# A change to a kernel

A Trainium2 kernel in Tile. Each change is traced through the code before it is run; then its result is given, and at the end why.

## The inputs

From the reference program:

~~~python
kernel_name = 'mk_metaformer_d2_conv_nchw256_62c28a'
~~~

The reference program's inputs, by name, type and shape:

~~~text
x: float32 [8, 256, 32, 32]
L0_conv_ln_w: float32 [256]
L0_conv_ln_b: float32 [256]
L0_conv_W_in: float32 [256, 1024]
L0_conv_conv_w: float32 [512, 4]
L0_conv_conv_b: float32 [512]
L0_conv_W_x: float32 [512, 48]
L0_conv_W_dt: float32 [16, 512]
L0_conv_b_dt: float32 [512]
L0_conv_A_log: float32 [512, 16]
L0_conv_Dp: float32 [512]
L0_conv_W_out: float32 [512, 256]
L0_ffn_gate_w: float32 [256, 8]
L0_ffn_gate_b: float32 [8]
L0_ffn_W1: float32 [8, 256, 512]
L0_ffn_b1: float32 [8, 512]
L0_ffn_W2: float32 [8, 512, 256]
L0_ffn_b2: float32 [8, 256]
L1_conv_w_hw: float32 [32, 1, 3, 3]
L1_conv_b_hw: float32 [32]
L1_conv_w_w: float32 [32, 1, 1, 11]
L1_conv_b_w: float32 [32]
L1_conv_w_h: float32 [32, 1, 11, 1]
L1_conv_b_h: float32 [32]
L1_conv_ln_g: float32 [32]
L1_conv_ln_b: float32 [32]
L1_conv_in_proj_w: float32 [128, 32]
L1_conv_conv1d_w: float32 [64, 1, 4]
L1_conv_conv1d_b: float32 [64]
L1_conv_x_proj_w: float32 [34, 64]
L1_conv_dt_proj_w: float32 [64, 2]
L1_conv_dt_proj_b: float32 [64]
L1_conv_A_log: float32 [64, 16]
L1_conv_D: float32 [64]
L1_conv_out_proj_w: float32 [32, 64]
L1_ffn_attention_mask: float32 [8, 1, 1, 4096]
L1_ffn_wr: float32 [256, 1]
L1_ffn_br: float32 [1]
L1_ffn_w1: float32 [256, 1024]
L1_ffn_b1: float32 [1024]
L1_ffn_w2: float32 [1024, 256]
L1_ffn_b2: float32 [256]
~~~

## The kernel

This version passes the check below. Parts that the changes do not touch are left out, as marked.

~~~python
import heapq
from contextlib import ExitStack
import concourse.bass as bass
import concourse.tile as tile
from concourse import mybir
from concourse._compat import with_exitstack
from concourse.masks import make_identity
F32 = mybir.dt.float32
BF16 = mybir.dt.bfloat16
AF = mybir.ActivationFunctionType
ALU = mybir.AluOpType
AX = mybir.AxisListType
PSUM = bass.MemoryType.PSUM
DRAM = bass.MemoryType.DRAM
P = 128
B, C, L = 8, 256, 1024
N = 512
# ... lines 18 to 20 left out
E, HE = 8, 512
# ... lines 22 to 25 left out
NB = 16
NI = NB // 2
SB = 256
# ... lines 29 to 32 left out
UNIT_AT = [16, 48, 80, 112, 144, 176, 208, 240, 272, 304, 336, 368, 400, 432, 480, 512]
PLAN = [
    dict(put=7.03, experts=(180, 8.0), combine=(398, 2.34), taps=(471, 4.1), mamba=464, assemble=(496, 1.41), ranks=503, ffn=(532, 3.84), finish=(661, 2.76)),
    dict(put=4.68, experts=(357, 7.81), combine=(505, 1.12), taps=(550, 1.2), mamba=551, assemble=(563, 2.31), ranks=626, ffn=(745, 3.84), finish=(768, 4.5)),
    dict(put=5.28, experts=(465, 5), combine=(562, 2.94), taps=(619, 4.15), mamba=643, assemble=(689, 1.88), ranks=695, ffn=(808, 1.69), finish=(862, 4.62)),
# ... lines 38 to 43 stand in the diff
TAPS_B = [(0, 0)] + [(d, 0) for d in range(-5, 6) if d]
class Ctx:
    def __init__(self, tc):
        self.tc, self.nc, self.n = tc, tc.nc, 0
    def t(self, pool, shape, tag, dt=F32, bufs=None):
        self.n += 1
        return pool.tile(list(shape), dt, tag=tag, name=f"{tag}_{self.n}", bufs=bufs)
PE, ACT, DVE, POOL, SP = "PE", "ACT", "DVE", "POOL", "SP"
ENGINES = (PE, ACT, DVE, POOL, SP)
HOP = 0.08
# ... lines 54 to 58 left out
class Buf:
    def __init__(self, pool, line=None):
        self.pool, self.v, self.slot, self.left, self.last = pool, None, None, 0, 0.0
        self.line = line
        self.writers, self.readers, self.first = [], [], (float("inf"), 0)
        pool.bufs.append(self)
    def preset(self, tile):
        self.first, self.v, self.slot = (-1, 0), tile, 0
        self.pool.free.remove((0.0, 0))
        self.pool.taken += 1
        self.pool.handed += 1
        self.pool.out += 1
class Line:
    def __init__(self):
        self.bufs = []
    def begin(self):
# ... lines 75 to 81 stand in the diff
    def has(self, n, buf):
# ... lines 83 to 95 stand in the diff
        heir, make = self.heir
        new = 100 + len(heir.got)
        heir.got[new] = lambda: make(slot)
        heir.most, heir.late = heir.most + 1, (heir.late[0], heir.late[1] + 1)
        heir.free.append((at, new))
    def start(self):
        self.bufs.sort(key=lambda b: b.first)
# ... lines 103 to 110 stand in the diff
        self.out += 1
        if buf.line is not None:
            self.queue.remove(buf)
class Step:
    def __init__(self, engine, us, prio, run, table, lat, bufs, fresh):
        self.engine, self.us, self.prio, self.run, self.table, self.lat = engine, us, prio, run, table, lat
        self.bufs, self.fresh = bufs, fresh
        self.needs, self.then, self.waits, self.end = set(), [], 0, 0.0
        self.scan, self.opens = False, None
class Flow:
    def __init__(self, table):
        self.steps, self.table, self.warm = [], table, None
    def step(self, engine, us, prio, run, reads=(), writes=(), fills=(), claims=(), table=None, lat=0.0, scan=False):
        bufs = list(dict.fromkeys([*reads, *writes, *fills, *claims]))
        fresh = list(dict.fromkeys([*writes, *fills, *claims]))
        s = Step(engine, us * (PACE if engine == PE else 1.0), prio, run, table, lat, bufs, fresh)
        for b in fresh:
            b.first = min(b.first, (prio, len(self.steps)))
        s.scan = scan
        for b in reads:
            assert b.writers or b.slot is not None, "read before it is written"
            s.needs.update(b.writers)
        for b in writes:
            s.needs.update(b.writers, b.readers)
        for b in reads:
            b.readers.append(s)
        for b in (*writes, *fills):
            b.writers.append(s)
        for b in bufs:
            b.left += 1
        self.steps.append(s)
        return s
    def dma(self, prio, kb, run, reads=(), writes=(), fills=(), claims=(), us=0.4):
        return self.step(SP, us, prio, run, reads, writes, fills, claims, lat=3.4 + kb / 250)
    def run(self):
# ... lines 146 to 153 left out
        for pool in {b.pool for s in self.steps for b in s.bufs}:
# ... lines 155 to 158 left out
        scans = [(s.prio, s.n, s) for s in self.steps if s.scan]
        heapq.heapify(scans)
        left = len(self.steps)
        def earliest(s):
            at = now[s.engine]
            for d in s.needs:
                at = max(at, d.end + ((DRAIN if d.engine == PE else 0.0) + HOP if d.engine != s.engine or d.lat else 0.0))
            taken = {}
            for b in s.fresh:
                if b.v is None:
# ... lines 169 to 175 stand in the diff
        def choose(e, limit):
            heap, seen, able = ready[e], [], []
            while heap and len(seen) < 40 and heap[0][0] <= limit:
                seen.append(heapq.heappop(heap))
                s = seen[-1][2]
                at = earliest(s)
                if at is not None:
                    switch = s.table is not None and s.table != tables[0]
# ... lines 184 to 187 left out
            for i in able:
                if i is able[0] and i[3] <= now[e] + 0.05 or i[3] + i[4] <= able[0][3] + 0.3:
                    return i[2:]
            return able[0][2:] if able else None
        while left:
# ... lines 193 to 199 left out
            ready[s.engine].remove((s.prio, s.n, s))
            heapq.heapify(ready[s.engine])
            for b in s.fresh:
                if b.v is None:
                    b.pool.take(b)
            if s.opens is not None:
                s.opens.begin()
            if s.engine == PE and self.warm is not None and at - now[PE] > 0.7:
                self.warm(int(min((at - now[PE]) / 0.3, 8)), now[PE])
            if s.engine == ACT and s.table is not None and s.table != tables[0]:
                self.table(s.table)
                tables[0] = s.table
# ... lines 212 to 219 left out
            for b in s.bufs:
                b.left -= 1
                b.last = max(b.last, s.end)
                if not b.left:
                    b.pool.back(b.last, b.slot)
# ... lines 225 to 229 left out
def layers(g, ctx, x, a, out):
    tc, nc = g.tc, g.nc
    w = ctx.enter_context(tc.tile_pool(name="w0", bufs=1))
    p = ctx.enter_context(tc.tile_pool(name="p0", bufs=1))
    def load(shape, src, tag):
        t = g.t(w, shape, tag)
        nc.sync.dma_start(t, src)
        return t
    late_loads = []
    def load_late(shape, src, tag):
# ... lines 240 to 247 stand in the diff
    nc.vector.tensor_scalar_mul(centre[:, 1], g.mean256, -1.0)
    nc.vector.tensor_tensor(centre[:, 0], g.ident, centre[:, 1], ALU.add)
    ch = load([P, NC0, 23], a["ch0"], "ch0")
    lnw = load([P, KC, 2], a["ln0"], "ln0")
# ... lines 252 to 260 left out
    fb2 = w_dt[32:33, :C]
    late_loads.append(lambda: nc.sync.dma_start(fb2, a["fb2"]))
    w_out = g.t(w, [P, NC0, 2 * P + E], "w_out")
    w_out_src = a["W_out"].rearrange("(k p) n -> p k n", p=P)
    late_loads.append(lambda: nc.sync.dma_start(w_out[:, :, :P], w_out_src[:, :, :P]))
# ... lines 266 to 272 stand in the diff
    res = g.t(w, [P, KC, P + E], "res")
    nc.vector.tensor_copy(res[:, 0, :P], g.ident)
    nc.vector.tensor_copy(res[:, 1, E:], g.ident)
    gsum = g.t(w, [P, 1, E], "gsum")
    earlier = g.t(w, [P, P], "earlier")
# ... lines 278 to 289 left out
    nc.vector.tensor_tensor_scan(count, ones[:, :NX], ones[:, :NX], -1.0, ALU.mult, ALU.add)
    turn_of = g.t(w, [P, 1, E], "turn_of")
    nc.vector.tensor_scalar(turn_of[:, 0], count[:, :E], -1.0, float(E), ALU.mult, ALU.add)
# ... lines 293 to 309 left out
    neg_a1 = g.t(w, [P, DS], "neg_a1")
# ... lines 311 to 327 left out
    tables = {"exp": "natural_log_exp_and_others"}
    def table(name):
        if name in tables:
            nc.scalar.preload_act_table_set(tables[name])
    flow = Flow(table)
    step, dma = flow.step, flow.dma
    def tiles(tag, shape, n, dt=F32, where=None, in_order=True, **kw):
        return Pool(lambda i: g.t(p if where is None else where, shape, f"{tag}{i}", dt, 1), n, in_order, **kw)
    def x_whole(i):
        return g.t(p, [P, KC * HE + FC], f"x{i}", bufs=1)
# ... lines 338 to 348 stand in the diff
        "xn": tiles("xn", [P, KC, N + 2], 1),
        "tail": tiles("tail", [P, NC0, 3], 1),
        "pre": tiles("pre", [P, 3 + N], 2),
        "xs0": tiles("xs0_", wide2, 1), "xs1": tiles("xs1_", wide2, 1),
        "sz0": tiles("sz0_", wide2, 1), "sz1": tiles("sz1_", wide2, 1),
# ... lines 354 to 356 left out
        "rows": tiles("rows", [4 * DS, N], 4, where=g.dram),
        "bc": tiles("bc", wide2, 4),
        "dbu": tiles("dbu", wide2, 6, free=shared, late=(PLAN[0]["taps"][0] - 8, 4)),
        "state": tiles("state", [P, NC0, DS], 2),
        "raw": tiles("raw", [P, N // P, E], 2),
        "mv": tiles("mv", [P, N // P, 2], 2),
        "bn": tiles("bn", [P, 2, 6], 2, in_order=False),
        "xo": tiles("xo", [P, 2, C], 3, in_order=False),
        "gx": tiles("gx", [P, NB, C], 4, where=g.dram),
# ... lines 366 to 372 left out
        "xg": tiles("xg", [P, 2, C], 2, in_order=False),
        "slots_y": tiles("slots_y", [NX * SB, C], 2, where=g.dram),
        "xb": tiles("xb", [P, 2, C], 2, in_order=False),
        "we": tiles("we", [P, KC * HE + FC], 3, in_order=False),
        "xbt": tiles("xbt", [P, KC, SB], 1, in_order=False),
        "hid": tiles("hid", [P, FC, SB], 2, in_order=False),
        "ys": tiles("ys", [P, 2, C], 2, in_order=False),
        "wdiag": tiles("wdiag", [P, 2, P], 2, in_order=False),
        "xc": tiles("xc", [P, 2, C], 3, in_order=False),
    }
    pool["x"].left_to(pool["we"], x_whole)
    for name, heir in (("xs1", "dbu"), ("dt1", "bc"), ("sz1", "bc")):
        pool[name].left_to(pool[heir], pool[name].make)
    pool["dtx1"].left_to(pool["xg"], lambda i: pool["dtx1"].make(i)[:, :, :C])
    readers = {"x": [[] for _ in slots_x], "t": [[] for _ in slots_t]}
    pool["token"] = Pool(lambda i: i, 8, in_order=False)
    pool["slots_x"] = Pool(lambda i: i, len(slots_x))
    pool["slots_t"] = Pool(lambda i: i, len(slots_t))
    def buf(name, line=None):
        b = Buf(pool[name], line)
        if line is not None:
            line.bufs.append(b)
        return b
    last_put = [False]
    def gpsimd(us, prio, run, reads=(), writes=(), fills=(), lat=0.0, scan=False):
        def go():
            last_put[0] = False
            run()
        return step(POOL, us, prio, go, reads, writes, fills, lat=lat, scan=scan)
    def banks(n=1):
        return [buf("mm") for _ in range(n)]
    still = g.t(w, [P, P], "still", BF16)
    nc.gpsimd.memset(still, 0.0)
    wide = still.unsqueeze(1).to_broadcast([P, N // P, P])
    live = [None]
    def warm(n, now):
        if live[0] is not None:
            for _ in range(n):
                nc.tensor.matmul(live[0].v[:, 0], still, wide, start=False, stop=False)
        elif pool["y"].free and pool["y"].free[0][0] < now:
            t = pool["y"].make(0)
# ... lines 414 to 418 left out
    def other_weights(prio):
# ... lines 420 to 424 left out
        dma(prio, 1500, loads, writes=[loaded], us=9.0)
# ... lines 426 to 444 left out
        def rest():
# ... lines 446 to 449 left out
            nc.vector.tensor_copy(bias1, t.v[:, 40:42])
            nc.vector.tensor_reduce(wsum1, ch1[:, COL_CONV : COL_CONV + 4], AX.X, ALU.add)
            nc.vector.scalar_tensor_tensor(
                bias1[:, 0:1], bias1[:, 0:1], wsum1, ch1[:, COL_CB : COL_CB + 1], ALU.mult, ALU.add
            )
# ... lines 455 to 461 stand in the diff
            neg_a1, ch1[:, COL_A : COL_A + DS], AF.Exp), [loaded], [weights], table="exp")
        step(DVE, 3.0, prio + 2, rest, [loaded, t, w_xm, taps1], [weights])
    def clear_slots(prio):
        zero = buf("xg")
        cols = SB * C // P
        gpsimd(0.4, prio, lambda: nc.gpsimd.memset(zero.v, 0.0), writes=[zero])
        for i in range(len(slots_x)):
            for at in range(0, NX, 4):
                m = min(4, NX - at)
                def clear(i=i, at=at, m=m):
                    to = slots_x[i].rearrange("(p r) c -> p (r c)", p=P)[:, at * cols : (at + m) * cols]
                    readers["x"][i].append(nc.sync.dma_start(
                        to.rearrange("p (m r) -> p m r", m=m),
                        zero.v.rearrange("p h c -> p (h c)").unsqueeze(1).to_broadcast([P, m, cols])).ins)
# ... lines 476 to 478 left out
        b, hf = u["b"], u["hf"]
# ... lines 480 to 485 left out
    def norm(i, prio):
        u = units[i]
        hf = u["hf"]
# ... lines 489 to 498 left out
        def rstd():
            r = sq.v[:, :N]
            nc.scalar.activation(r, var.v, AF.Ln, bias=g.eps_vim, scale=1.0 + 1e-5)
            nc.scalar.activation(r, r, AF.Exp, scale=-0.5)
        def scaled(k):
            nc.vector.scalar_tensor_tensor(xn.v[:, k, :N], xc[k].v, lnw[:, k, 0:1], sq.v[:, :N], ALU.mult, ALU.mult)
# ... lines 505 to 508 left out
        step(ACT, 1.3, prio + 1.5, rstd, [var], [sq], table="exp")
        for k in range(KC):
            step(DVE, 0.74, prio + 2, lambda k=k: scaled(k), [xc[k], sq], fills=[xn])
        def shifted():
            for k in range(KC):
                nc.gpsimd.tensor_scalar(xn.v[:, k, :N], xn.v[:, k, :N], lnw[:, k, 1:2], None, ALU.add)
        gpsimd(1.2, prio + 2.2, shifted, [], [xn])
    def project(i, cp, z, prio):
        u = units[i]
        hf = u["hf"]
        name = ("sz" if z else "xs") + str(cp)
        dst = u[name] = buf(name)
        xn = u["xn"]
        if not z and hf == 0 and cp == 0:
            u["tail"] = buf("tail")
        if z:
            for n in range(2):
                (t,) = banks()
                def gates(t=t, n=n):
                    for h in range(2):
                        at = (2 * n + h) * P
                        for k in range(KC):
                            nc.tensor.matmul(
                                t.v[:, h * C : (h + 1) * C], xn.v[:, k, at : at + P], w_z[:, k, cp * C : (cp + 1) * C],
# ... lines 533 to 540 left out
                step(ACT, 0.65, prio + 2, silu, [t], fills=[dst], table="silu")
            return
        for n in range(2):
            c = 2 * cp + n
# ... lines 545 to 551 left out
            step(ACT, 0.6, prio + n + 0.2, lambda t=t, pre=pre: nc.scalar.copy(pre.v[:, 3:], t.v), [t], fills=[pre])
# ... lines 553 to 566 left out
            step(ACT, 0.7, prio + 2, lambda n=n, tc_=tc_, c=c: nc.scalar.activation(
                dst.v[:, n], tc_.v, AF.Silu, bias=ch[:, c, COL_CB : COL_CB + 1]), [tc_], fills=[dst], table="silu")
    def rows_of(i, prio):
# ... lines 570 to 573 left out
        def product(cp):
            for c in (2 * cp, 2 * cp + 1):
                nc.tensor.matmul(t.v[: 4 * DS], w_x[:, c], u[f"xs{cp}"].v[:, c % 2], start=c == 0, stop=c == NC0 - 1)
        for cp in range(2):
            step(PE, 1.8, prio, lambda cp=cp: product(cp), [u[f"xs{cp}"]], [t], claims=[dbl])
# ... lines 579 to 585 stand in the diff
            step(PE, 0.9, prio, lambda n=n, left=left, right=right: nc.tensor.matmul(
                v[n].v, left, right(), start=True, stop=True), [made], [v[n]], claims=[*v, l, dts])
            step(ACT, 0.6, prio + 0.5, lambda n=n: nc.scalar.activation(l.v[:, n * N : (n + 1) * N], v[n].v, AF.Abs), [v[n]], fills=[l])
            if not soon:
                step(ACT, 0.6, prio + 0.6, lambda n=n: nc.scalar.activation(dts.v[:, n], v[n].v, AF.Relu), [v[n]], fills=[dts])
        step(ACT, 1.1, prio + 1, lambda: nc.scalar.activation(l.v, l.v, AF.Exp, scale=-1.0), [], [l], table="exp")
        step(ACT, 1.15, prio + 1, lambda: nc.scalar.activation(l.v, l.v, AF.Ln, bias=g.one), [], [l], table="exp")
        if soon:
            for n in range(2):
                step(DVE, 0.72, prio + 1.5, lambda n=n: nc.vector.scalar_tensor_tensor(
                    dts.v[:, n], v[n].v, 0.0, l.v[:, n * N : (n + 1) * N], ALU.max, ALU.add), [v[n], l], fills=[dts])
        else:
# ... lines 598 to 603 stand in the diff
        dbl = u["dbl"]
# ... lines 605 to 611 stand in the diff
        for k in range(N // P):
            nc.tensor.matmul(
                y.v[:, n, k * P : (k + 1) * P], src[:, k * P : (k + 1) * P], g.ident,
                start=start and k == 0, stop=stop and k == N // P - 1, is_transpose=True,
            )
    def scan_pair(prio, dts, dtxs, n, bt, ct, y, scales, initial, last, stop, paired, turned=False):
# ... lines 618 to 635 stand in the diff
        def sums():
            if stop and n == 0:
                live[0] = None
            for j in range(1 if paired else 2):
                if turned:
                    turned_onto(y, n, dbu.v[:, j], False, stop and (paired or j == 1))
                    continue
                nc.tensor.matmul(
                    y.v[:, n], g.ident, dbu.v[:, j], start=False, stop=stop and (paired or j == 1)
                )
        step(PE, (0.45 if turned else 0.9) * (1 if paired else 2), prio + 2.5, sums, [dbu], [y], scan=True)
    def start_y(y, skips, xs, prio):
        def go(n):
            nc.tensor.matmul(y.v[:, n], skips[n], xs.v[:, n], start=True, stop=False)
            if n == 0:
                live[0] = y
        for n in range(2):
            step(PE, 0.9, prio, lambda n=n: go(n), [xs], fills=[y])
    def start_turned(y, xs, cp, prio):
        own = buf("dbu")
        def scaled():
            for n in range(2):
                c = 2 * cp + n
                nc.gpsimd.tensor_scalar(own.v[:, n], xs.v[:, n], ch[:, c, COL_D : COL_D + 1], None, ALU.mult)
# ... lines 660 to 663 left out
        gpsimd(1.2, prio, scaled, [xs], [own])
        for n in range(2):
            step(PE, 0.45, prio, lambda n=n: go(n), [own], fills=[y])
    def turn_back(sz, prio):
# ... lines 668 to 673 left out
        for n in range(2):
            step(ACT, 0.6, prio + 0.2, lambda n=n: nc.scalar.copy(sz.v[:, n], t[n].v), [t[n]], [sz])
    def end_y(y, sz, prio):
        for n in range(2):
            step(DVE, 0.72, prio, lambda n=n: nc.vector.tensor_tensor(
                sz.v[:, n], sz.v[:, n], y.v[:, n], ALU.mult), [y], [sz])
    def scan_unit(i, pos):
        u = units[i]
        if u["hf"] == 0:
            u["state"] = buf("state")
        else:
            u["state"] = units[i - 1]["state"]
        state = u["state"]
        for cp in range(2):
            y = buf("y")
            start_turned(y, u[f"xs{cp}"], cp, pos + DS * cp)
            for sp in range(DS // 2):
                at = pos + DS * cp + 2 * sp
                both = buf("bc"), buf("bc")
                for j in range(2):
                    row = j * DS + 2 * sp
                    dma(at - 6, 512, lambda j=j, row=row, both=both: nc.sync.dma_start(
                        both[j].v, u["rows"].v[row : row + 2].partition_broadcast(P)), [u["rows"]], [both[j]])
                for n in range(2):
                    c = 2 * cp + n
                    scan_pair(
# ... lines 700 to 706 stand in the diff
            turn_back(u[f"sz{cp}"], pos + DS * (cp + 1) + 0.5)
    def small_rstd(mv, rstd, shift, eps, prio, made, fill):
        step(ACT, 0.5, prio, lambda: (
            nc.scalar.activation(rstd(), mv()[:, :, 1:2], AF.Ln, bias=eps),
            nc.scalar.activation(rstd(), rstd(), AF.Exp, scale=-0.5)), made, fills=fill[:1], table="exp")
        def product():
            nc.gpsimd.tensor_tensor(shift(), mv()[:, :, 0:1], rstd(), ALU.mult)
            nc.gpsimd.tensor_scalar(shift(), shift(), -1.0, None, ALU.mult)
        gpsimd(0.3, prio, product, [*made, fill[0]], fills=fill[1:])
    def tokens(i, prio):
# ... lines 717 to 725 left out
        for j in range(nb):
# ... lines 727 to 747 left out
            step(DVE, 0.17, now + 0.5, lambda po=po, j=j: nc.vector.tensor_copy(
# ... lines 749 to 754 left out
        gpsimd(0.2, now - 1, lambda: nc.gpsimd.tensor_scalar(mv.v[:, :, 0:1], mv.v[:, :, 0:1], -1.0 / C, None, ALU.mult), [], [mv])
# ... lines 756 to 761 left out
        step(ACT, 0.5, now, lambda: (
            nc.scalar.activation(rstd.v[:, blks], mv.v[:, :, 1:2], AF.Ln, bias=g.eps5, scale=1.0 / C),
            nc.scalar.activation(rstd.v[:, blks], rstd.v[:, blks], AF.Exp, scale=-0.5)), [mv], fills=[rstd], table="exp")
        gpsimd(0.2, now, lambda: nc.gpsimd.tensor_tensor(
            shift.v[:, blks], mv.v[:, :, 0:1], rstd.v[:, blks], ALU.mult), [mv, rstd], fills=[shift])
        def gate():
            lg = grp["logits"].v[:, blks]
            wide = [P, nb, E]
            nc.gpsimd.tensor_tensor(raw.v, raw.v, grp["rstd"].v[:, blks].to_broadcast(wide), ALU.mult)
            nc.gpsimd.tensor_tensor(lg, gsum.to_broadcast(wide), grp["shift"].v[:, blks].to_broadcast(wide), ALU.mult)
            nc.gpsimd.tensor_tensor(lg, lg, raw.v, ALU.add)
            nc.gpsimd.tensor_tensor(lg, lg, gate_b.unsqueeze(1).to_broadcast(wide), ALU.add)
        gpsimd(0.8, now, gate, [grp["rstd"], grp["shift"]], [raw], [grp["logits"]])
    def route(n, prio):
# ... lines 776 to 789 left out
        def softmax2():
            tot = small([P, NB, 1], 0)
            nc.vector.tensor_reduce(tot, lg.v, AX.X, ALU.add)
            nc.vector.reciprocal(tot, tot)
            nc.vector.tensor_tensor(lg.v, lg.v, tot.to_broadcast(wide), ALU.mult)
        def sels():
            return [small(wide, 384 + 128 * i) for i in range(3)]
        def choose(i):
            left, one, same = small(wide, 128), small([P, NB, 1], 0), small(wide, 256)
            sel, sel1, sel2 = sels()
            if i:
                nc.vector.scalar_tensor_tensor(left, sel1, -2.0, lg.v, ALU.mult, ALU.add)
# ... lines 802 to 804 left out
            nc.vector.tensor_tensor(same, same, turn_of.to_broadcast(wide), ALU.mult)
            nc.vector.tensor_reduce(one, same, AX.X, ALU.max)
            nc.vector.tensor_tensor(to, same, one.to_broadcast(wide), ALU.is_equal)
            if i:
                nc.vector.tensor_tensor(sel, sel1, sel2, ALU.add)
# ... lines 810 to 814 left out
        def sums():
# ... lines 816 to 818 left out
            nc.vector.tensor_tensor_scan(
                upto.rearrange("p e j -> p (e j)"), carry.rearrange("p e j -> p (e j)"),
                per_block.rearrange("p e j -> p (e j)"), 0.0, ALU.mult, ALU.add,
# ... lines 822 to 825 left out
            slot = small(wide, 768)
            nc.vector.tensor_tensor(
                slot, upto.rearrange("p e j -> p j e"), pt.v[:, :P].rearrange("p (j e) -> p j e", e=E), ALU.add
            )
        expert = grp["expert"] = buf("expert")
        def ends():
            most = NB * P // SB
            parts = small([P, E, most], 0)
            nc.vector.tensor_scalar(parts, count[:, :most].unsqueeze(1).to_broadcast([P, E, most]), float(SB), None, ALU.mult)
            nc.vector.tensor_tensor(parts, small([P, E, 1], 896).to_broadcast([P, E, most]), parts, ALU.is_gt)
            blocks = small([P, E], 904)
            nc.vector.tensor_reduce(blocks.unsqueeze(2), parts, AX.X, ALU.add)
            end = small([P, E], 912)
            nc.vector.tensor_tensor_scan(end, ones[:, :E], blocks, 0.0, ALU.mult, ALU.add)
        def ends2():
            end, blocks = small([P, E], 912), small([P, E], 904)
            of = small([P, NX, E], 0)
            nc.vector.tensor_tensor(
                of, end.unsqueeze(1).to_broadcast([P, NX, E]), count[:, :NX].unsqueeze(2).to_broadcast([P, NX, E]), ALU.is_le
            )
            ef = small([P, NX], 256)
            nc.vector.tensor_reduce(ef.unsqueeze(2), of, AX.X, ALU.add)
# ... lines 848 to 850 left out
            slot = small(wide, 768)
# ... lines 852 to 898 left out
        step(POOL, 1.4, prio, run, sources, fills=[slots], lat=3.0)
# ... lines 900 to 907 left out
        dma(prio, 256, run, [slots], [xb]).opens = line
# ... lines 909 to 930 left out
        at = []
# ... lines 932 to 940 left out
    def turn(xb, line, prio):
# ... lines 942 to 948 left out
        step(PE, 0.7, prio, go, [xb], [t], claims=[xbt])
# ... lines 950 to 969 left out
    def second(hid, we, prio, extra=None):
# ... lines 971 to 1001 left out
    def acc_tile(i):
        return pool["dbu"].tile(i).rearrange("p a n -> p (a n)").rearrange("p (h w) -> p h w", h=32)
# ... lines 1004 to 1019 left out
    def combine(n, prio, each):
# ... lines 1021 to 1024 left out
        for m in range(NI):
            j, i = m // 2 * 2, m % 2
            two = slice(j, j + 2)
# ... lines 1028 to 1032 left out
            late = n >= 2
            for h in range(2):
                blk = i * NI + j + h
                ys, ds = buf("ys", line), None if late else buf("wdiag", line)
                for q in range(2):
                    idx, wt = grp[f"slot{q}"], grp[f"weight{q}"]
# ... lines 1039 to 1042 left out
                    if not late:
                        step(ACT, 0.4, now - 1, lambda q=q, ds=ds, wt=wt, blk=blk: nc.scalar.activation(
                            ds.v[:, q], g.ident, AF.Copy, scale=wt.v[:, blk]), [wt], fills=[ds])
                def product(h=h, blk=blk, ys=ys, ds=ds, xc=xc, t=t):
                    rows = slice(32 * (blk // 4), 32 * (blk // 4) + 32)
                    at = t.v[:, h * C : (h + 1) * C]
                    if ds is not None:
# ... lines 1050 to 1052 left out
                    nc.tensor.matmul(at, grp["cwt"].v[rows], b2[rows, blk % 4], start=ds is None, stop=True)
                def weighted(h=h, blk=blk, ys=ys, xo=xo, t=t):
                    nc.vector.scalar_tensor_tensor(
                        xo.v[:, h], ys.v[:, 0], grp["weight0"].v[:, blk], t.v[:, h * C : (h + 1) * C], ALU.mult, ALU.add
                    )
                    nc.vector.scalar_tensor_tensor(
                        xo.v[:, h], ys.v[:, 1], grp["weight1"].v[:, blk], xo.v[:, h], ALU.mult, ALU.add
                    )
                if late:
                    step(PE, 0.5, now, product, [grp["cwt"], xc], fills=[t], claims=[xo])
                    step(DVE, 1.2, now + 0.2, weighted, [ys, t, grp["weight0"], grp["weight1"]], fills=[xo])
# ... lines 1064 to 1066 left out
            if late:
                step(DVE, 0.9, now + 0.3, lambda xo=xo, xc=xc: nc.vector.tensor_tensor(
                    xo.v, xo.v, xc.v, ALU.add), [xc], [xo])
            else:
                step(ACT, 0.6, now + 0.3, lambda xo=xo, t=t: nc.scalar.copy(
                    xo.v, t.v.rearrange("p (h c) -> p h c", h=2)), [t], [xo])
            dma(now + 0.5, 256, lambda xo=xo, two=two, i=i: nc.sync.dma_start(x1.v[:, two, i], xo.v), [xo], fills=[x1])
# ... lines 1074 to 1078 left out
            step(DVE, 1.1, now + 0.5, stats, [xo], [bn], [mv])
            small_rstd(lambda two=two, i=i: mv.v[:, two, i], lambda two=two, i=i: rs.v[:, two, i, 0:1],
                       lambda two=two, i=i: rs.v[:, two, i, 1:2], g.eps6, now + 0.7, [mv], [rs, rs])
            if i == 0:
                xz = buf("xz")
            for h in range(2):
                step(ACT, 0.4, now + 0.8, lambda h=h, i=i, xz=xz, xo=xo, j=j: nc.scalar.activation(
                    xz.v[:, h].rearrange("p (q i c) -> p i q c", q=4, i=2)[:, i],
                    xo.v[:, h, P:].rearrange("p (q c) -> p q c", q=4),
                    AF.Identity, bias=rs.v[:, j + h, i, 1:2], scale=rs.v[:, j + h, i, 0:1]), [xo, rs], fills=[xz])
            if i:
# ... lines 1090 to 1096 left out
                def evict(k, tz=tz, h0=4 * j):
                    src = tz.v[:, k * 2 * P : (k + 1) * 2 * P].rearrange("p (h w) -> p h w", w=32)
                    dst = pad_a[:, 1 + h0 : 9 + h0, 5:37] if k == 0 else pad_b[:, 5 + h0 : 13 + h0]
                    nc.scalar.copy(dst, src)
                for k in range(2):
                    step(ACT, 0.4, now + 1, lambda k=k, f=evict: f(k), [tz], fills=[(at_a, at_b)[k]])
    def taps_of(n, prio, each):
        grp = groups[n]
        acc_a, acc_b = grp["acc_a"], grp["acc_b"] = buf("acc_a"), buf("acc_b")
        for k, (acc, at, taps, scale, m) in enumerate(
            [(acc_a, grp["pad_a"], TAPS_A, taps_a, P), (acc_b, grp["pad_b"], TAPS_B, taps_b, DI1)]
        ):
            for i, (dy, dx) in enumerate(taps):
                def go(i=i, dy=dy, dx=dx, acc=acc, scale=scale, m=m, k=k, taps=taps):
# ... lines 1111 to 1114 left out
                    if i == 0:
                        nc.scalar.activation(acc.v[:m], src, AF.Identity, bias=scale[:, len(taps) :], scale=scale[:, 0:1])
                    else:
                        nc.vector.scalar_tensor_tensor(acc.v[:m], src, scale[:, i : i + 1], acc.v[:m], ALU.mult, ALU.add)
                now = prio + each * (i + k * len(TAPS_A))
                step(DVE if i else ACT, 1.7, now, go, [at], [acc])
    def mamba_in(n, prio, prio_z):
# ... lines 1122 to 1126 left out
        step(DVE, 1.25, prio, lambda: nc.vector.transpose(
            mt.v[:m], pad_b[DI1:, 5:37].rearrange("p h w -> p (h w)")), [grp["pad_b"]], [mt])
        xc, var = banks(2), banks(2)
        for hf in range(2):
# ... lines 1131 to 1138 left out
            def rstd(hf=hf, cols=cols):
                r = sq.v[:m, cols]
                nc.scalar.activation(r, var[hf].v[:m], AF.Ln, bias=g.eps5[:m])
                nc.scalar.activation(r, r, AF.Exp, scale=-0.5)
            step(ACT, 1.3, prio + 2, rstd, [var[hf]], [sq], table="exp")
            def scaled(hf=hf, cols=cols):
                def by_token(t):
                    return t.rearrange("p (h c) -> p h c", c=32)
                nc.vector.scalar_tensor_tensor(
                    tokens_in(slice(3, 3 + L)).rearrange("p (c h) -> p h c", h=32)[:, 16 * hf : 16 * hf + 16],
                    by_token(xc[hf].v[:m]), lnw1[:, 0:1], by_token(sq.v[:m, cols]), ALU.mult, ALU.mult,
                )
            step(DVE, 1.0, prio + 2.5, scaled, [xc[hf], sq], fills=[xn])
        gpsimd(0.2, prio + 2, lambda: nc.gpsimd.tensor_copy(tokens_in(slice(3)), edge1), fills=[xn])
        xs, sz = grp["xs"], grp["sz"] = buf("xs0"), buf("sz0")
        dts, dtxs = grp["dt"], grp["dtx"] = buf("dt0"), buf("dtx0")
        rows, parts = [], []
        for hf in range(2):
# ... lines 1157 to 1162 left out
            step(PE, 3.6, prio + 3, conv, [xn], [t], claims=[xs])
            step(ACT, 0.7, prio + 4, lambda hf=hf, t=t: nc.scalar.activation(
                xs.v[:, hf], t.v, AF.Silu, bias=bias1[:, 0:1]), [t], fills=[xs], table="silu")
        for hf in range(2):
# ... lines 1167 to 1169 left out
            step(ACT, 0.7, prio_z + 1, lambda hf=hf, t=t: nc.scalar.activation(
                sz.v[:, hf], t.v, AF.Silu, bias=bias1[:, 1:2]), [t], fills=[sz], table="silu")
        for hf in range(2):
            (t,) = banks()
            dbl, rw = buf("dbl"), buf("rows")
            m6 = 6 * DS
            step(PE, 0.9, prio + 4.5, lambda hf=hf, t=t: nc.tensor.matmul(
                t.v[:m6], w_x1, xs.v[:, hf], start=True, stop=True), [xs], [t], claims=[dbl])
            step(ACT, 0.6, prio + 5, lambda t=t, dbl=dbl: nc.scalar.activation(
                dbl.v[:m6], t.v[:m6], AF.Identity, bias=g.ident[:m6, 4:5]), [t], [dbl])
# ... lines 1180 to 1186 stand in the diff
        state, y = buf("state1"), buf("y")
        start_y(y, [skip1, skip1], grp["xs"], pos)
        for sp in range(DS // 2):
            for hf in range(2):
                both = buf("bc"), buf("bc")
                for j in range(2):
                    def fetch(j=j, hf=hf, sp=sp, both=both):
                        at = j * DS + 2 * sp
                        rows = grp["rows"][hf].v.rearrange("(i m) n -> i m n", i=2)[:, at : at + 2]
                        nc.sync.dma_start(both[j].v.rearrange("p s n -> p (s n)"), rows.rearrange(
                            "i s n -> i (s n)").unsqueeze(0).to_broadcast([DI1, 2, 2 * N]))
                    dma(pos + 2 * sp + hf - 6, 512, fetch, [grp["rows"][hf]], [both[j]])
                scan_pair(
# ... lines 1200 to 1206 stand in the diff
    def mamba_out(n, prio):
        grp = groups[n]
        om, m = buf("sq"), 2 * GC
        for hf in range(2):
            (t,) = banks()
            step(PE, 0.9, prio, lambda hf=hf, t=t: nc.tensor.matmul(
                t.v[:m], w_out1, grp["sz"].v[:, hf], start=True, stop=True), [grp["sz"]], [t], claims=[om])
            step(ACT, 0.6, prio + 0.5, lambda hf=hf, t=t: nc.scalar.copy(
# ... lines 1215 to 1217 left out
        step(DVE, 1.25, prio + 1, lambda: nc.vector.transpose(
            acc.v[DI1:].rearrange("p h w -> p (h w)"), om.v[:m]), [om], fills=[acc])
    def assemble(n, prio, each):
# ... lines 1221 to 1223 left out
        step(DVE, 0.2, prio - 1, lambda: nc.vector.tensor_scalar(
            rs.v[:, :, :, 2:3], rs.v[:, :, :, 0:1], 1.0, None, ALU.add), [], [rs])
        for j in range(NI):
# ... lines 1227 to 1233 left out
            def added(xc=xc, t=t):
                at = xc.v[:, :, P:].rearrange("p i (q c) -> p q i c", q=4)
                nc.vector.tensor_tensor(at, t.v[:, : 2 * P].rearrange("p (q i c) -> p q i c", q=4, i=2), at, ALU.add)
            step(DVE, 0.45, now + 0.5, added, [t, xc], fills=[xc])
            for i in range(2):
                step(ACT, 0.4, now, lambda i=i, j=j, xc=xc: nc.scalar.activation(
                    xc.v[:, i, :P], xc.v[:, i, :P], AF.Identity, bias=rs.v[:, j, i, 1:2], scale=rs.v[:, j, i, 2:3]),
# ... lines 1241 to 1243 left out
            def stats(xc=xc, bn=bn, junk=junk, j=j):
# ... lines 1245 to 1249 left out
                for i in range(2):
                    at = i * NI + j
                    nc.vector.scalar_tensor_tensor(
                        junk.v[:, :C], xc.v[:, i], 1.0, wr, ALU.mult, ALU.mult, accum_out=tok.v[:, 2, at]
                    )
            step(DVE, 1.0, now + 0.7, stats, [xc], [bn, junk], [tok])
    def ranks(n, prio):
# ... lines 1257 to 1259 left out
        step(ACT, 0.5, prio, lambda: (
            nc.scalar.activation(col[3](), col[1](), AF.Ln, bias=g.eps5),
            nc.scalar.activation(col[3](), col[3](), AF.Exp, scale=-0.5)), [], [tok], table="exp")
        def weights():
            nc.vector.scalar_tensor_tensor(col[4](), col[0](), -1.0, col[3](), ALU.mult, ALU.mult)
            nc.vector.tensor_tensor(col[5](), col[2](), col[3](), ALU.mult)
            nc.vector.scalar_tensor_tensor(col[5](), col[4](), wr_sum, col[5](), ALU.mult, ALU.add)
            nc.vector.tensor_scalar(col[5](), col[5](), br, None, ALU.add)
            nc.vector.tensor_scalar(col[6](), col[3](), 1.0, None, ALU.add)
        step(DVE, 0.9, prio + 0.2, weights, [], [tok])
        slot = grp["slot_t"] = buf("slot_t")
        for i in range(2):
            now = prio + 1 + 6 * i
            r, junk = buf("ranks"), buf("junk")
            step(DVE, 0.1, now, lambda r=r: nc.vector.memset(r.v, 0.0), [], [r])
            for hf in range(2):
# ... lines 1276 to 1283 left out
                for k in range(NI):
                    def beaten(k=k, i=i, hf=hf, t=t, r=r, junk=junk):
                        mine = tok.v[:, 5, i * NI + k]
                        cut = min(max(k * P - hf * N, 0), N)
                        if cut:
                            col = 2 if cut < N else hf
                            nc.vector.tensor_scalar(
                                junk.v[:, :cut], t.v[:, :cut], mine, None, ALU.is_ge, ALU.add,
                                accum_out=r.v[:, k, col : col + 1],
                            )
                        if cut < N:
                            nc.vector.tensor_scalar(
                                junk.v[:, cut:], t.v[:, cut:], mine, None, ALU.is_gt, ALU.add,
                                accum_out=r.v[:, k, hf : hf + 1],
                            )
                        if k // 4 == hf:
                            own = slice(k % 4 * P, (k % 4 + 1) * P)
                            nc.vector.scalar_tensor_tensor(
                                junk.v[:, :P], t.v[:, own], mine, later, ALU.is_equal, ALU.mult,
                                accum_out=r.v[:, k, 3:4],
                            )
                    step(DVE, 1.1 if k // 4 == hf else 0.7, now + 2 * hf + 0.2 * k, beaten, [t, tok], [junk, r])
            def order(i=i, r=r):
                blks = slice(i * NI, (i + 1) * NI)
                rank = r.v[:, :, 4:5]
                nc.vector.tensor_reduce(rank, r.v[:, :, :4], AX.X, ALU.add)
                flat = r.v[:, :, 4]
                nc.vector.tensor_copy(slot.v[:, 0, blks], flat)
                nc.vector.tensor_scalar(slot.v[:, 1, blks], flat, float(TOP), None, ALU.min)
                nc.vector.scalar_tensor_tensor(
                    tok.v[:, 7, blks], rank, TOP - 0.5, tok.v[:, 5, blks], ALU.is_lt, ALU.mult
                )
            step(DVE, 0.8, now + 4, order, [], [r, slot, tok])
    def feed_forward(n, prio, each):
        grp = groups[n]
        tok, slot = grp["tok"], grp["slot_t"]
        slots = [buf("slots_t") for _ in range(2)]
        for i in range(2):
            for j2 in range(NI // 2):
                xg = buf("xg")
                now = prio + each * (0.5 * j2 + 2 * i)
                dma(now - 2, 256, lambda xg=xg, i=i, j2=j2: nc.sync.dma_start(
                    xg.v, grp["x2"].v[:, i, 2 * j2 : 2 * j2 + 2]), [grp["x2"], slot], [xg])
                for h in range(2):
                    at = i * NI + 2 * j2 + h
                    step(ACT, 0.59, now, lambda xg=xg, h=h, at=at: nc.scalar.activation(
                        xg.v[:, h], xg.v[:, h], AF.Identity, bias=tok.v[:, 4, at], scale=tok.v[:, 3, at]),
                        [tok, xg], fills=[xg])
                for h in range(2):
                    at = i * NI + 2 * j2 + h
                    put("t", slots_t, slots[i], lambda at=at: slot.v[:, 0, at : at + 1],
                        lambda xg=xg, h=h: xg.v[:, h], grp, now + 0.5, f"toks{n}_{i}", [xg, slot])
        grp["y2"] = [buf("y2") for _ in range(2)]
        for i in range(2):
            for b in range(2):
                now = prio + each * (4 + 2 * (2 * i + b))
                xb, line = get_rows("t", slots_t, slots[i], b, grp, f"toks{n}_{i}", now - 4)
                xbt = turn(xb, line, now - 1)
                yb = buf("xo")
                for half in range(2):
# ... lines 1344 to 1346 left out
                    def add(o=o, yb=yb, half=half):
                        ov = o.v.rearrange("p (h c) -> p h c", h=2)
                        if half:
                            nc.vector.tensor_tensor(yb.v, yb.v, ov, ALU.add)
# ... lines 1351 to 1354 left out
    def finish(n, prio, each):
        grp = groups[n]
        tok, slot = grp["tok"], grp["slot_t"]
# ... lines 1358 to 1393 left out
        for cp in range(2):
# ... lines 1395 to 1398 left out
        for cp in range(2):
# ... lines 1400 to 1433 left out
def kernel_body(ctx: ExitStack, tc: tile.TileContext, a: dict, out: bass.AP):
# ... lines 1435 to 1438 left out
    g.psum = ctx.enter_context(tc.tile_pool(name="ps0", bufs=1, space=PSUM))
# ... lines 1440 to 1553 left out
~~~

## The check

Each version is built for the chip and then run in the instruction-level simulator with its race detector on. The run must end, and the outputs must be finite and agree with the reference within bounds. A version can fail by a data race, a semaphore race, a deadlock, NaN or inf, wrong values, a read of memory that it has not written, or a refusal by the build. The simulator fills memory that was never written with NaN and refuses most reads of bytes that still belong to an earlier tile. Tile gives a tile its slot at its first write; tiles of one tag take their slots in the order in which the code first writes them, while other ready work may be reordered; a deadlock over slots is found when the kernel is built.

## Change 1, to the kernel above

~~~diff
--- before.py
+++ after.py
@@ -38,6 +38,8 @@
     dict(put=2.65, experts=(593, 4), combine=(692, 0.33), taps=(755, 1.54), mamba=775, assemble=(786, 0.43), ranks=793, ffn=(857, 1.8), finish=(881, 3.07)),
 ]
 WARM = True
+PAIRS = 2
+FAR = 3e38
 LATE = 560
 COL_CONV, COL_A, COL_CB, COL_DT, COL_D = 0, 4, 20, 21, 22
 TAPS_A = [(0, 0)] + [(0, d) for d in range(-5, 6) if d] + [(r, d) for r in (-1, 1) for d in (-1, 0, 1)]
@@ -75,7 +77,8 @@
         for b in self.bufs:
             b.pool.queue.append(b)
 class Pool:
-    def __init__(self, make, n, in_order=True, free=None, late=None):
+    def __init__(self, make, n, in_order=True, free=None, late=None, pairs=None):
+        self.pairs = pairs
         self.make, self.free, self.in_order = make, [(0.0, i) for i in range(n)] if free is None else free, in_order
         self.bufs, self.queue, self.taken, self.out, self.most, self.late = [], [], 0, 0, n, late or (float("inf"), n)
         self.heir, self.got, self.handed = None, {}, 0
@@ -83,13 +86,23 @@
         most = self.late[1] if buf.first[0] >= self.late[0] else self.most
         if buf.line is not None and self.queue[:1] != [buf]:
             return False
-        return len(self.free) >= n and self.out + n <= most and buf.turn < self.taken + n
+        return len(self.choices()) >= n and self.out + n <= most and buf.turn < self.taken + n
+    def choices(self):
+        if self.pairs is None:
+            return sorted(self.free)
+        at = {slot: time for time, slot in self.free}
+        if self.pairs:
+            return sorted((max(at[k], at[k + 1]), k // 2) for k in at if k % 2 == 0 and k + 1 in at)
+        return [i[1:] for i in sorted((slot ^ 1 in at, time, slot) for time, slot in self.free)]
     def left_to(self, heir, make):
         self.heir = heir, make
     def tile(self, slot):
         return self.got[slot]() if slot in self.got else self.make(slot)
     def back(self, at, slot):
         self.out -= 1
+        if self.pairs:
+            self.free.extend([(at, 2 * slot), (at, 2 * slot + 1)])
+            return
         if self.heir is None or self.handed < len(self.bufs):
             self.free.append((at, slot))
             return
@@ -103,8 +116,12 @@
         for n, b in enumerate(self.bufs):
             b.turn = n if self.in_order else 0
     def take(self, buf):
-        slot = min(self.free)
-        self.free.remove(slot)
+        slot = self.choices()[0]
+        if self.pairs:
+            for i in [i for i in self.free if i[1] // 2 == slot[1]]:
+                self.free.remove(i)
+        else:
+            self.free.remove(slot)
         buf.slot, buf.v = slot[1], self.tile(slot[1])
         self.handed += 1
         self.taken += self.in_order
@@ -169,7 +186,7 @@
                     k = taken[b.pool] = taken.get(b.pool, 0) + 1
                     if not b.pool.has(k, b):
                         return None
-                    at = max(at, sorted(b.pool.free)[k - 1][0] + HOP)
+                    at = max(at, max(i[0] for i in b.pool.choices()[:k]) + HOP)
             if s.engine == SP and len(flying) >= QUEUE:
                 at = max(at, sorted(flying)[-QUEUE])
             return at
@@ -240,8 +257,6 @@
         t = g.t(w, shape, tag)
         late_loads.append(lambda: nc.sync.dma_start(t, src))
         return t
-    def setup_ps():
-        return g.t(g.psum, [P, N], "mm0", bufs=1)
     x_first = g.t(p, [P, KC * HE + FC], "x0", bufs=1)[:, : KC * N].rearrange("p (k n) -> p k n", k=KC)
     nc.sync.dma_start(x_first, x[0].rearrange("(k p) h w -> p k (h w)", p=P)[:, :, :N])
     centre = g.t(w, [P, 2, P], "centre")
@@ -266,7 +281,7 @@
     late_loads.append(lambda: nc.sync.dma_start(w_out[:, :, P + E :], w_out_src[:, :, P:]))
     neg_a = g.t(w, [P, NC0, DS], "neg_a")
     nc.scalar.activation(neg_a, ch[:, :, COL_A : COL_A + DS], AF.Exp)
-    nc.vector.tensor_scalar_mul(neg_a, neg_a, -1.0)
+    nc.vector.tensor_scalar(neg_a, neg_a, -1.0, -1e-30, ALU.mult, ALU.min)
     gate_w = load_late([P, KC, E], a["gate_w"].rearrange("(k p) e -> p k e", p=P), "gate_w")
     gate_b = load_late([P, E], a["gate_b"].partition_broadcast(P), "gate_b")
     b2 = load_late([P, 4, C], a["b2"], "b2")
@@ -338,11 +353,12 @@
     def x_tile(i):
         return x_whole(i)[:, : KC * N].rearrange("p (k n) -> p k n", k=KC)
     free = [(0.0, i) for i in range(6)]
+    twos = [g.t(g.psum, [P, 2, N], f"two{i}") for i in range(3)]
     wide2 = [P, 2, N]
     shared = [(0.0, i) for i in range(6)]
     pool = {
-        "mm": tiles("mm", [P, N], 4, where=g.psum, in_order=False, free=free, late=(LATE, 5)),
-        "da": tiles("mm", [P, N], 3, where=g.psum, free=free),
+        "mm": Pool(lambda i: twos[i // 2][:, i % 2], 4, in_order=False, free=free, late=(LATE, 5), pairs=False),
+        "da": Pool(lambda i: twos[i], PAIRS, free=free, pairs=True),
         "y": tiles("y", wide2, 1, where=g.psum),
         "x": Pool(x_tile, 2),
         "sq": tiles("sq", [P, 2 * N], 2),
@@ -455,7 +471,7 @@
             nc.vector.tensor_scalar(edge1, lnw1[:, 1:2].to_broadcast([2 * GC, 3]), -1.0, None, ALU.mult)
             nc.vector.tensor_tensor(w_tap1, taps(), xm().unsqueeze(1).to_broadcast([2 * GC, 4, P]), ALU.mult)
             nc.vector.tensor_reduce(wr_sum, wr, AX.X, ALU.add)
-            nc.vector.tensor_scalar_mul(neg_a1, neg_a1, -1.0)
+            nc.vector.tensor_scalar(neg_a1, neg_a1, -1.0, -1e-30, ALU.mult, ALU.min)
             nc.vector.tensor_scalar_mul(skip1, g.ident, ch1[:, COL_D : COL_D + 1])
         step(PE, 5.0, prio + 1, products, [loaded, w_out_t, w_xm], [t])
         step(ACT, 0.25, prio + 1, lambda: nc.scalar.activation(
@@ -579,7 +595,7 @@
         step(ACT, 0.6, prio + 0.5, lambda: nc.scalar.activation(
             dbl.v[: 4 * DS], t.v[: 4 * DS], AF.Identity, bias=g.ident[: 4 * DS, DR0 : DR0 + 1]), [t], [dbl])
         dma(prio + 0.5, 64, lambda: nc.sync.dma_start(rows.v[: 2 * DS], dbl.v[2 * DS : 4 * DS]), [dbl], [rows])
-    def delta(parts, dts, dtxs, xs, prio, soon=False):
+    def delta(parts, dts, dtxs, xs, prio, soon=False, heads=()):
         v, l = banks(2), buf("sq")
         for n in range(2):
             left, right, made = parts[n]
@@ -598,6 +614,8 @@
             gpsimd(2.4, prio + 1.5, lambda: nc.gpsimd.tensor_tensor(
                 dts.v.rearrange("p n t -> p (n t)"), dts.v.rearrange("p n t -> p (n t)"), l.v, ALU.add), [l], [dts])
         gpsimd(2.4, prio + 2, lambda: nc.gpsimd.tensor_tensor(dtxs.v, dts.v, xs.v, ALU.mult), [dts, xs], [dtxs])
+        for n in heads:
+            gpsimd(0.1, prio + 2.1, lambda n=n: nc.gpsimd.memset(dts.v[:, n, :1], FAR), [], [dts])
     def dt_of(i, cp, prio):
         u = units[i]
         dts, dtxs = u[f"dt{cp}"], u[f"dtx{cp}"] = buf(f"dt{cp}"), buf(f"dtx{cp}")
@@ -605,7 +623,7 @@
         parts = [
             (w_dt[: DR0 + 1, c * P : (c + 1) * P], lambda: dbl.v[: DR0 + 1], dbl) for c in (2 * cp, 2 * cp + 1)
         ]
-        delta(parts, dts, dtxs, u[f"xs{cp}"], prio, soon=i == 0)
+        delta(parts, dts, dtxs, u[f"xs{cp}"], prio, i == 0, () if u["hf"] else range(2))
     def paired(i, sp):
         return (sp + 1) * PAIRED[i] // (DS // 2) > sp * PAIRED[i] // (DS // 2)
     def turned_onto(y, n, src, start, stop):
@@ -618,18 +636,21 @@
         dbu = buf("dbu")
         gpsimd(2.45, prio, lambda: nc.gpsimd.tensor_tensor(
             dbu.v, dtxs.v[:, n : n + 1].to_broadcast(wide2), bt.v, ALU.mult), [dtxs, bt], [dbu], scan=True)
+        h = buf("da")
         for j in range(2):
-            h = buf("da")
-            step(ACT, 0.69, prio, lambda j=j, h=h: nc.scalar.activation(
-                h.v, dts.v[:, n], AF.Exp, scale=scales(j)), [dts], [h], table="exp", scan=True)
-            at = [] if initial is None else [initial[0]]
-            step(DVE, 1.25, prio, lambda j=j, h=h: nc.vector.tensor_tensor_scan(
-                h.v, h.v, dbu.v[:, j], 0.0 if initial is None else initial[1](j), ALU.mult, ALU.add),
-                [dbu, *at], [h], scan=True)
-            if last is not None:
-                step(ACT, 0.19, prio, lambda j=j, h=h: nc.scalar.copy(last[1](j), h.v[:, N - 1 :]), [h], fills=[last[0]])
-            step(DVE, 0.68, prio, lambda j=j, h=h: nc.vector.tensor_tensor(
-                dbu.v[:, j], h.v, ct.v[:, j], ALU.mult), [h, ct], [dbu], scan=True)
+            step(ACT, 0.69, prio, lambda j=j: nc.scalar.activation(
+                h.v[:, j], dts.v[:, n], AF.Exp, scale=scales(j)), [dts], fills=[h], table="exp", scan=True)
+            if initial is not None:
+                step(DVE, 1.25, prio, lambda j=j: nc.vector.tensor_tensor_scan(
+                    h.v[:, j], h.v[:, j], dbu.v[:, j], initial[1](j), ALU.mult, ALU.add),
+                    [dbu, initial[0]], [h], scan=True)
+        if initial is None:
+            step(DVE, 2.32, prio, lambda: nc.vector.tensor_tensor_scan(
+                h.v.rearrange("p s n -> p (s n)"), h.v.rearrange("p s n -> p (s n)"),
+                dbu.v.rearrange("p s n -> p (s n)"), 0.0, ALU.mult, ALU.add), [dbu], [h], scan=True)
+        if last is not None:
+            step(ACT, 0.19, prio, lambda: nc.scalar.copy(last[1](), h.v[:, :, N - 1 :]), [h], fills=[last[0]])
+        step(DVE, 1.22, prio, lambda: nc.vector.tensor_tensor(dbu.v, h.v, ct.v, ALU.mult), [h, ct], [dbu], scan=True)
         if paired:
             gpsimd(1.3, prio + 2.3, lambda: nc.gpsimd.tensor_tensor(
                 dbu.v[:, 0], dbu.v[:, 0], dbu.v[:, 1], ALU.add), [], [dbu])
@@ -700,7 +721,7 @@
                         at + n, u[f"dt{cp}"], u[f"dtx{cp}"], n, *both, y,
                         lambda j, c=c, sp=sp: neg_a[:, c, 2 * sp + j : 2 * sp + j + 1],
                         (state, lambda j, c=c, sp=sp: state.v[:, c, 2 * sp + j : 2 * sp + j + 1]) if u["hf"] else None,
-                        None if u["hf"] else (state, lambda j, c=c, sp=sp: state.v[:, c, 2 * sp + j : 2 * sp + j + 1]),
+                        None if u["hf"] else (state, lambda c=c, sp=sp: state.v[:, c, 2 * sp : 2 * sp + 2].unsqueeze(2)),
                         sp == DS // 2 - 1, paired(i, sp), True,
                     )
             end_y(y, u[f"sz{cp}"], pos + DS * (cp + 1))
@@ -1180,7 +1201,7 @@
             dma(prio + 5, 128, lambda dbl=dbl, rw=rw: nc.sync.dma_start(rw.v, dbl.v[2 * DS : m6]), [dbl], [rw])
             rows.append(rw)
             parts.append((w_dt1, lambda dbl=dbl: dbl.v[:5], dbl))
-        delta(parts, dts, dtxs, xs, prio + 5)
+        delta(parts, dts, dtxs, xs, prio + 5, heads=(0,))
         grp["rows"] = rows
     def mamba_scan(n, pos):
         grp = groups[n]
@@ -1200,7 +1221,7 @@
                     pos + 2 * sp + hf, grp["dt"], grp["dtx"], hf, *both, y,
                     lambda j, sp=sp: neg_a1[:, 2 * sp + j : 2 * sp + j + 1],
                     (state, lambda j, sp=sp: state.v[:, 2 * sp + j : 2 * sp + j + 1]) if hf else None,
-                    None if hf else (state, lambda j, sp=sp: state.v[:, 2 * sp + j : 2 * sp + j + 1]),
+                    None if hf else (state, lambda sp=sp: state.v[:, 2 * sp : 2 * sp + 2].unsqueeze(2)),
                     sp == DS // 2 - 1, paired(len(units) + n, sp),
                 )
         end_y(y, grp["sz"], pos + DS)
~~~

### Trace

1. The hunks, in order.
- Constants: `PAIRS = 2`, `FAR = 3e38`.
- `Pool.__init__`: new field `pairs`.
- `has`, `choices`, `back`, `take`: slot choice and return, with a pair mode.
- `earliest`: ready time taken from `choices()`.
- `setup_ps` removed (tag `mm0`).
- `neg_a`, and later `neg_a1`: multiply by -1, then min with -1e-30.
- `twos`: three PSUM tiles [P, 2, N]. `mm` hands out halves, `da` hands out whole tiles.
- `delta`: new `heads`, memsetting column 0 of `dts.v[:, n]` on POOL. `dt_of` passes both n for hf 0, and the second layer passes `(0,)`.
- `scan_pair`: one `da` pair per call, a joined scan where `initial` is None, one state copy, one product.
- The two callers: the state view becomes [P, 2, 1].

2. PSUM space. A half is 512 fp32 = 2048 bytes, one bank. Each `two{i}` is 4096 bytes, two banks, so three give 6. `y` is [P, 2, N], 2 more, for 8 banks of 8. Previously `mm0` to `mm5` gave 6 plus 2, the same total. Any other use of tag `mm0` would be a ninth bank. The printed `mm0` users were `setup_ps` and the two `tiles("mm", ...)` pools, and all three are gone. Callers of `setup_ps` in omitted lines cannot be judged; no printed line calls it.

3. Slot arithmetic for `mm`, with six slots free. `choices` sorts by `slot ^ 1 in at`; all are True, so slot 0 at time 0.0 wins and `take` removes (0.0, 0). Next, slot 1 has key False because 0 is absent, so it goes first. The third take gives slot 2. `i[1:]` restores (time, slot), exactly the tuple held in `free`, so `remove` finds it. The last slot, 5, maps to `twos[2][:, 1]`, in range.

4. Slot arithmetic for `da`. With 0 and 1 taken, `choices` finds k = 2 and 4 and returns pairs 1 and 2. `take` removes every entry with `i[1] // 2 == 1`, that is 2 and 3. `tile(1)` is `twos[1]`, since `got` is empty. `back(at, 1)` adds slots 2 and 3 again. Both pools share the same list object `free`, altered in place. Can a pair and a half overlap? No: both entries leave the list together and come back together.

5. Other pools have `pairs` None: `choices` is `sorted(self.free)`, its first entry the same as `min(self.free)`. `back` falls through to the old heir code. For k tiles, `earliest` takes the maximum of the first k times, which equals the old value `[k - 1][0]`.

6. Can fragmentation block `da` for ever? Five `mm` banks, allowed after LATE, may touch all three pairs, so no pair is free for a time, where one single bank was always left before. A lasting stop needs an `mm` holder that waits on a scan. These printed holders claim their targets with the first matmul: `claims=[*v, l, dts]`, `claims=[dbl]`, `claims=[xs]`, `claims=[om]`. `delta` takes both v banks together with l and dts. Once claimed, the v banks are read by ACT or DVE steps that need no `da`. The `project` lines for `pre` are omitted, so that holder stays open.

7. Persistent PSUM tiles. `mm` formerly made a fresh tile per use; now reuse is ordered by the access history of `twos[i]`. A later matmul into a half must follow its earlier reader, and Tile derives that from the same bytes and bank. ACT on bank 1 during a DVE scan of bank 0 touches different banks, which the Trainium skill's PSUM page says is clean. A matmul with `start=True` clears only its own bank's bits, so the partner half keeps its accumulation.

8. `scan_pair` with `initial` None. exp j=0 and j=1 fill `h.v[:, 0]` and `h.v[:, 1]`. The joined scan lists `[h]` as a write, so it needs both exp steps, and reads dbu after the POOL product. All 1024 elements are written first. The scan's inputs are PSUM `h` and SBUF `dbu`; the product's are `h` and `ct`. That is one PSUM input per DVE instruction, legal. Output is fp32, in place at matching positions. Crossing from bank to bank in the free dimension is an access the skill's SBUF page reports as measured for VectorE and ScalarE PSUM reads and writes.

9. Does the joined scan leak j=0 into j=1? At flat index 512, the state is `da[512] * h[511] + dbu[512]`. `da[512]` is exp(neg_a * dts[:, n, 0]) with dts = 3e38. The weakest neg_a, -1e-30, gives -3e8 and exp 0. With neg_a = -16 the product overflows fp32 to -inf, and exp of -inf is 0, as the skill's ScalarE page states. So `0 * h[511] + dbu[512]`, with finite h, is the proper fresh start. At index 0 the initial 0.0 makes the decay irrelevant. No NaN arises, because neg_a is never 0 and the product is never 0 * inf.

10. Is the true dt lost before its use? The memset has `[], [dts]`, so it needs `b.writers` and `b.readers`. `dtxs` was stepped before it with `[dts, xs]` and is among the readers, and both the `soon` and the other branch's writers precede. The scans' exps read dts after the memset is a writer. Tile tracks the same bytes, including POOL to ACT.

11. Which chunks carry a head? In the first layers n is a channel block, so a unit with hf 0 needs both n, and `range(2)` gives both. With hf 1 the tuple is empty, and the separate scans use real decays with `state`. In the second layer n is the time half: hf 0 has `initial` None and head 0, and hf 1 keeps its real first decay. The coverage matches the None cases exactly. 3e38 is below the fp32 maximum.

12. State copy: `h.v[:, :, N - 1 :]` is [P, 2, 1] and so is `state.v[:, c, 2 * sp : 2 * sp + 2].unsqueeze(2)`. For sp = 0 columns 0 and 1 are written, for sp = 7 columns 14 and 15, all below DS = 16. The hf 1 scan lists `initial[0]` as a read, so the copies come first.

13. For hf 1, exp j=1 is a fill and has no edge to scan j=0. Its bytes are the other half, so either order is right. The final product lists `h` as a read and needs both scans.

14. Weighing. Values, banks, shapes and ordering close on printed lines. The remaining risks are an unseen caller of `setup_ps` or tag `mm0`, and a hold-and-wait by an `mm` user in omitted lines now that a pair can be unavailable. The riskiest new access is the joined scan across the two halves, closed by `nc.gpsimd.memset(dts.v[:, n, :1], FAR)` and the clamp at -1e-30. The forecast is a pass.

Verdict before the run: it passes the check (chance of passing: 79 in 100).

### Result

The version produced NaN or inf.

~~~text
NonfiniteError: dt.float32@dt0_0_80_315_set:[[1024, 128], [1, 512]]_scaled_and_biased has 128 nonfinite elements, 0.1953125%
~~~

## Trying a fix

The message names `dt0_0` after the activation's scale and bias: 128 nonfinite elements in a [128, 512] view. Of 65536 values that is 0.1953125%, one per partition, which fits the one column that `memset(dts.v[:, n, :1], FAR)` fills. `scan_pair` runs Exp on `dts.v[:, n]` with `scale=scales(j)`. With `FAR = 3e38`, any scale below about -1.13 takes the product past fp32's 3.4e38 to -inf; -16 would need -4.8e39. Exp would turn -inf into 0, but the check refuses the nonfinite operand before that. `FAR = 3e38` set it off. A repair that keeps the `FAR` head needs one whose product stays finite for every decay, yet is far below -104 for the weakest one. Lowering FAR alone to 1e20 breaks the second half for a decay at the clamp, as 1e20 times -1e-30 gives Exp near 1. So FAR and both clamps, `neg_a` and `neg_a1`, move together.

~~~diff
--- before.py
+++ after.py
@@ -40,5 +40,5 @@
 WARM = True
 PAIRS = 2
-FAR = 3e38
+FAR = 1e20
 LATE = 560
 COL_CONV, COL_A, COL_CB, COL_DT, COL_D = 0, 4, 20, 21, 22
@@ -282,5 +282,5 @@
     neg_a = g.t(w, [P, NC0, DS], "neg_a")
     nc.scalar.activation(neg_a, ch[:, :, COL_A : COL_A + DS], AF.Exp)
-    nc.vector.tensor_scalar(neg_a, neg_a, -1.0, -1e-30, ALU.mult, ALU.min)
+    nc.vector.tensor_scalar(neg_a, neg_a, -1.0, -1e-17, ALU.mult, ALU.min)
     gate_w = load_late([P, KC, E], a["gate_w"].rearrange("(k p) e -> p k e", p=P), "gate_w")
     gate_b = load_late([P, E], a["gate_b"].partition_broadcast(P), "gate_b")
@@ -472,5 +472,5 @@
             nc.vector.tensor_tensor(w_tap1, taps(), xm().unsqueeze(1).to_broadcast([2 * GC, 4, P]), ALU.mult)
             nc.vector.tensor_reduce(wr_sum, wr, AX.X, ALU.add)
-            nc.vector.tensor_scalar(neg_a1, neg_a1, -1.0, -1e-30, ALU.mult, ALU.min)
+            nc.vector.tensor_scalar(neg_a1, neg_a1, -1.0, -1e-17, ALU.mult, ALU.min)
             nc.vector.tensor_scalar_mul(skip1, g.ident, ch1[:, COL_D : COL_D + 1])
         step(PE, 5.0, prio + 1, products, [loaded, w_out_t, w_xm], [t])
~~~

The weakest decay now gives 1e20 * -1e-17 = -1000, whose Exp is 0 in fp32, and the product stays finite for decays up to about 3.4e18 in size. The clamp alters only decays weaker than 1e-17, which is negligible. No shape, tile or ordering changes. What remains is a fault that the early stop hid, in the paired PSUM slots or the joined scan. A pass is likely. Chance of passing: 85 in 100.

The patched version passed the check.

The pass confirms that a head of 1e20 with both clamps at -1e-17 keeps every scaled input the run met finite, and that no hidden fault followed; it was not run on a chip. The patch cures the fault for the check and keeps the joined scans and the pairs. It gives up only the exact value of decays weaker than 1e-17. Neither a lower `FAR` alone nor either clamp alone was run, and the message does not show that any decay in the run is weak enough to need the new clamps.

## Why change 1 failed

The deciding rule comes from the message: the checker tests the scaled and biased input of an activation, before the exponential is taken. Before the change `dts` held only computed steps and each scan had its own start, 0.0 or the saved state, so no huge value met a scale. On the chip the overflow would most likely be harmless (not run): the ScalarE page of the Trainium skill states that exp maps -Inf after the affine to 0, the value intended at the head.

On a chip. Only the checker objects to this; by the code and the pages no harm to the result on a chip follows (not run).

The trace in hindsight. Step 9 missed the failure. It wrote "the product overflows fp32 to -inf, and exp of -inf is 0", and closed with "No NaN arises". It had the event on the page and passed over it, assuming that only the result of the exponential counts, although the check as stated fails a version by "NaN or inf". The ScalarE page settles the chip's result, not what the simulator accepts inside an instruction.

Step 14 repeated the error by naming the memset of `FAR` and the clamp at -1e-30 as what closes the risk: the memset supplies the value that overflows, and the clamp bounds the small magnitudes and does nothing about the large ones. The patched version keeps both lines and changes only their constants.

To carry over. When a huge finite sentinel feeds an activation with a scale, multiply it by the scales of largest and smallest magnitude and add any bias: for this check the first result must stay inside fp32 before the function is applied, and where exp is meant to give 0 the second must still drive it there.
